# A change to a kernel

A Trainium2 kernel in raw Bass. Each change is traced through the code before it is run; then its result is given, and at the end why.

## The inputs

From the reference program:

~~~python
kernel_name = 'mk_audio_tower_d1_tok_audfeat512_r4_9bf9b0'
~~~

The reference program's inputs, by name, type and shape:

~~~text
x: float32 [32, 256, 64]
L0_tok_kernel: float32 [9, 64, 128]
L0_tok_bias: float32 [128]
L0_attn_in_proj_w: float32 [128, 644]
L0_attn_conv_w: float32 [384, 1, 4]
L0_attn_conv_b: float32 [384]
L0_attn_dt_bias: float32 [4]
L0_attn_A_log: float32 [4]
L0_attn_D_skip: float32 [4]
L0_attn_norm_w: float32 [256]
L0_attn_out_proj_w: float32 [256, 128]
L0_ffn_ln_in_g: float32 [128]
L0_ffn_ln_in_b: float32 [128]
L0_ffn_router_w: float32 [128, 16]
L0_ffn_router_b: float32 [16]
L0_ffn_ew1: float32 [16, 128, 512]
L0_ffn_eb1: float32 [16, 512]
L0_ffn_ew2: float32 [16, 512, 128]
L0_ffn_eb2: float32 [16, 128]
L0_ffn_sw1: float32 [128, 256]
L0_ffn_sb1: float32 [256]
L0_ffn_sw2: float32 [256, 128]
L0_ffn_sb2: float32 [128]
L0_ffn_ff_ln_g: float32 [128]
L0_ffn_ff_ln_b: float32 [128]
L0_ffn_ff_w1: float32 [128, 512]
L0_ffn_ff_b1: float32 [512]
L0_ffn_ff_w2: float32 [512, 128]
L0_ffn_ff_b2: float32 [128]
~~~

## The kernel

This version passes the check below. Parts that the changes do not touch are left out, as marked.

~~~python
import concourse.bass as bass
from concourse import mybir
from collections import namedtuple
from contextlib import ExitStack
Unit = namedtuple("Unit", "u n q")
def rounds(eng, first, last, turn, stops):
    at = first
    for r in sorted(stops) + [last]:
        if r > at:
            with eng.Fori(at, r) as i:
                turn(i)
        if r in stops:
# ... lines 13 to 53 left out
def later(eng, counter, value):
    if not isinstance(value, int) or value > 0:
        eng.wait_ge(counter, value)
def audio_tower(nc, x2, tok_kernel, tok_bias, in_proj, conv_w, conv_b, dt_bias, A_log, D_skip, norm_w,
# ... lines 58 to 66 left out
    SEQS, LIN, CIN, TAPS = 32, 256, 64, 9
    L = LIN - TAPS + 1
    F = 128
    CH = L // 2
    UNITS = SEQS // 2
    NCH = 2 * SEQS
    UT = 2 * L
    NH, HD, NS = 4, 64, 64
# ... lines 75 to 77 left out
    E, DH, DSH = 16, 512, 256
# ... lines 79 to 83 left out
    T = SEQS * L
    BLK = 128
    NBLK = (2 * T) // BLK + E - 1
    CAP = (T // BLK + 1) * BLK
# ... lines 88 to 93 left out
    GROUPS = [range(u, u + 2) for u in range(0, UNITS - 2, 2)] + [range(u, u + 1) for u in (UNITS - 2, UNITS - 1)]
# ... lines 95 to 101 left out
    NFIRST = 8 * FIRST_ROUNDS + 3
# ... lines 103 to 108 stand in the diff
            return ctx.enter_context(nc.sbuf_tensor(name, shape, dt))
        def sem(name):
            return ctx.enter_context(nc.semaphore(name))
        ident = sb("ident", [128, 128])
        ones_col = sb("ones_col", [128, 1])
# ... lines 114 to 120 stand in the diff
        tokb = sb("tokb", [CH, F])
# ... lines 122 to 125 left out
        a_log = sb("a_log", [CH, NH])
        a_neg = sb("a_neg", [CH, 4, NH])
        d_col = sb("d_col", [128, 2])
# ... lines 129 to 164 left out
        ve3 = sb("ve3", [CH, 4])
        rs3 = sb("rs3", [CH, 4])
# ... lines 167 to 177 left out
        Hb = h_all[0:CH, :]
        MOE = moe_all[0:CH, :]
        LG = sb("LG", [CH, NCH * E])
        ARENA = 31480
        arena_at = nc.sbuf_base
        arena = sb("arena", [128, ARENA])
        pos = [0]
        def take(parts, *shape):
            n = 1
            for k in shape:
                n *= k
            v = arena[0:parts, pos[0]:pos[0] + n]
            pos[0] += n
            assert pos[0] <= ARENA, pos[0]
            if len(shape) == 2:
                v = v.rearrange("p (a b) -> p a b", b=shape[1])
            if len(shape) == 3:
                v = v.rearrange("p (a b c) -> p a b c", b=shape[1], c=shape[2])
            return v
# ... lines 197 to 209 left out
        def take_pair(name, shape):
# ... lines 211 to 214 left out
            for part in ("hi", "lo"):
                pos[0] += pos[0] % 8 and 8 - pos[0] % 8
                pair.append(nc.alloc_sbuf_tensor_at(f"{name}_{part}", shape, mybir.dt.float32r,
                                                    offset=arena_at + 4 * pos[0]))
                pos[0] += n
# ... lines 220 to 226 stand in the diff
        x_all = early(128, 2 * SEQS, CIN)
# ... lines 228 to 234 left out
        band = early(128, 4, CH)
# ... lines 236 to 239 left out
        iota_i = early(128, E).bitcast(i32)
# ... lines 241 to 253 stand in the diff
        st = take(CH, 4, 6)
# ... lines 255 to 266 left out
        factor = take(CH, 16, NK)
# ... lines 268 to 280 stand in the diff
        v_t = take(CH, 4 * F)
        v_b_at = pos[0]
# ... lines 283 to 307 left out
        pos[0] = tables_at
# ... lines 309 to 325 left out
        pos[0] = routed_at - E * (EW + DH)
# ... lines 327 to 332 left out
        pos[0] = 0
# ... lines 334 to 339 left out
        pos[0] = 0
        GY = [take(CH, 8, F) for _ in range(2)]
# ... lines 342 to 347 left out
        rest2 = take(CH, 4 * F)
        pos[0] = staged_at
        w_f1r = take_pair("w_f1r", [128, DH])
        w_f1s = take(128, DH)
        psum = ctx.enter_context(nc.psum_tensor("psum", [128, 8, 512], fp32))
        chain_count = {}
        def link(eng, counter, ins):
            chain_count[counter.name] = chain_count.get(counter.name, 0) + 1
            ins.then_inc(counter, 1)
            eng.wait_ge(counter, chain_count[counter.name])
        XPARTS = 4
        ld_x = [sem(f"ld_x{n}") for n in range(XPARTS)]
        ld_tok = sem("ld_tok")
        ld_bias = sem("ld_bias")
        ld_proj = sem("ld_proj")
# ... lines 363 to 370 stand in the diff
        row_squares_ready = sem("row_squares_ready")
        windows_ready = sem("windows_ready")
        wsq_ready = sem("wsq_ready")
        ident_ready = sem("ident_ready")
        consts_ready = sem("consts_ready")
        states_ready = sem("states_ready")
        warm = sem("warm")
        scale_ready = sem("scale_ready")
        splits_ready = sem("splits_ready")
        wnorm_ready = sem("wnorm_ready")
# ... lines 381 to 387 stand in the diff
        def parts_at(t):
            return {0: [1], 1: [2, 3]}.get(t, [])
        def rows(v, parts):
# ... lines 391 to 397 stand in the diff
                 "lg_ready up_psum up_used ffn_scaled down_psum moe_ready staged mask_ready ranks_psum "
                 "slots_ready idx_ready seen_ready total_psum tail_ready entry_ready entry_psum "
                 "diff_ready gate_ready late_load first_load tails_filled counted table_ready")
# ... lines 401 to 406 stand in the diff
        def at(t, lag):
# ... lines 408 to 416 left out
        def rows_of(u):
            return slice(4 * F * u, 4 * F * (u + 1))
        XROW, EOFF, FOFF = 0, 256, 512
        names = "xT_psum hT_ready w1_ready up_psum eh_ready down_psum yo_ready"
# ... lines 421 to 428 stand in the diff
        with nc.Block() as block:
            x2t = x2.rearrange("(n p) c -> p n c", p=128)
            @block.sync
            def _(sp):
                def load(u):
                    later(sp, S.xT_psum, u - 1)
                    sp.dma_start(xin[u % 2], x2t[:, 4 * u:4 * u + 4, :]).then_inc(x_in[u % 2], 16)
# ... lines 436 to 467 left out
                sp.wait_ge(zeros_ready, 1)
# ... lines 469 to 476 stand in the diff
                    sp.dma_start(w1v[:, e0:e1, DH + NF:EW], rows(eb2[e0:e1].rearrange("e f -> (e f)"), 128)
                                 .rearrange("p o (e f) -> p (o e) f", f=F)).then_inc(loaded, 16)
                sp.wait_ge(S.ip_ready, 4 * UNITS)
                sp.wait_ge(S.pd_ready, UNITS)
# ... lines 481 to 489 stand in the diff
                def rows_in(t):
# ... lines 491 to 493 left out
                def fill(e):
# ... lines 495 to 551 left out
            def _(pe):
# ... lines 553 to 604 left out
                def dt_projection(b, t):
# ... lines 606 to 611 stand in the diff
# ... lines 612 to 614 left out
                def bc_projection(b):
                    later(pe, S.ip_used, 4 * b)
                    product(psum[:, 3, 0:UT], [v[:, 512:640] for v in w_in2],
                            [v[:, :, PADL:] for v in hnT2[b % 2]], True, True).then_inc(S.bc_psum, 1)
                def projection(b, k, d):
# ... lines 620 to 628 left out
                    if k == 3:
                        pe.wait_ge(S.ip_used, 4 * b + 3)
                        if d is not None:
                            pe.wait_ge(S.up_used, 2 * d + 2)
# ... lines 633 to 636 left out
                    else:
                        for w in range(KC):
                            last = product(o, [v[:, w, part * 128:(part + 1) * 128] for v in w_tap2],
                                           [v[:, :, w:w + L] for v in hnT2[b % 2]], w == 0, w == KC - 1)
# ... lines 641 to 647 stand in the diff
                            last = nc.tensor.transpose(psum[0:CH, 5 + col // 512,
                                                            col % 512:col % 512 + 128],
                                                       XT[b % 2][:, k, j * CH:(j + 1) * CH], ident[:, :])
                    last.then_inc(S.px_ready, 1)
                def scores(c, n):
                    w = 2 * c + n
                    if n == 0:
                        later(pe, S.ms_ready, c)
                    else:
                        pe.wait_ge(S.m_ready, w)
                    pe.wait_ge(S.bct_ready, c + 1)
                    t0 = n * L
                    nc.tensor.matmul(psum[0:CH, 4, 0:L], BT[c % 2][:, t0:t0 + CH], CT[c % 2][:, t0:t0 + L],
                                     start=True, stop=True)
# ... lines 662 to 684 stand in the diff
# ... lines 685 to 687 left out
# ... lines 688 to 697 stand in the diff
# ... lines 698 to 704 left out
                    last.then_inc(S.po_ready, 1)
                def row_sums(c):
                    pe.wait_ge(S.sq_summed, c + 1)
# ... lines 708 to 714 stand in the diff
# ... lines 715 to 735 left out
                def shared_up(d, b):
# ... lines 737 to 740 left out
                    for k in range(2):
                        nc.tensor.matmul(psum[:, 2 + k, 0:UT], w_s1[:, k * 128:(k + 1) * 128], hhT,
                                         start=True, stop=True).then_inc(S.up_psum, 1)
                def shared_down(d, a, b):
                    if d == 0:
                        pe.wait_ge(S.ffn_scaled, 1)
                    pe.wait_ge(S.up_used, 2 * d + 2)
                    if a is not None:
                        pe.wait_ge(S.tanh_done, a + 1)
                    elif b is not None:
                        pe.wait_ge(S.dtu_ready, b + 1)
# ... lines 752 to 757 stand in the diff
                                                    SH[:, k, j * CH:(j + 1) * CH], w_s2[:, k, :],
                                                    start=(k == 0), stop=(k == 1))
                    last.then_inc(S.down_psum, 1)
# ... lines 761 to 787 left out
                for t in range(STEPS):
                    a, b, c, d = at(t, 0), at(t, 1), at(t, 2), at(t, 3)
                    m = routed(t)
# ... lines 791 to 797 stand in the diff
                    if a is not None: conv(a, b)
                    if d is not None: hh_transposes(d, a, t)
# ... lines 800 to 812 stand in the diff
# ... lines 813 to 892 left out
            def _(act):
# ... lines 894 to 898 left out
                def convT_copy(a):
                    act.wait_ge(S.convT_psum, a + 1)
                    later(act, S.conv_done, a)
                    nc.scalar.activation(cT, psum[:, 1, 0:UT], ACT.Copy).then_inc(S.cT_ready, 1)
                def tanh(a):
                    act.wait_ge(S.conv_done, a + 1)
                    if a % 4 == 0:
                        act.wait_ge(scale_ready, a // 4 + 1)
                    later(act, S.biased, a)
                    for j in range(4):
                        last = nc.scalar.activation(v_t[:, j * F:(j + 1) * F], psum[0:CH, 1, j * F:(j + 1) * F],
                                                    ACT.Tanh, scale=scale[:, 4 * a + j:4 * a + j + 1])
                    last.then_inc(S.tanh_done, 1)
                def relu(a):
                    act.wait_ge(S.biased, a + 1)
                    nc.scalar.activation(Hb[:, rows_of(a)], v_b, ACT.Relu).then_inc(S.h_ready, 1)
# ... lines 915 to 930 left out
                def hnT_copy(a):
                    act.wait_ge(S.hnT_psum, a + 1)
                    later(act, S.ip_ready, 4 * (a - 1))
                    nc.scalar.activation(hnT2[a % 2][0][:, :, PADL:],
                                         psum[:, 0, 0:UT].rearrange("p (b t) -> p b t", b=2),
                                         ACT.Copy).then_inc(S.hn_hi_ready, 1)
                def silu(b, k):
# ... lines 938 to 943 stand in the diff
# ... lines 944 to 947 left out
                def bc_begin(b):
                    act.wait_ge(S.bc_psum, b + 1)
                    later(act, S.bct_ready, b)
                    nc.scalar.activation(bc_sum.rearrange("p b t -> p (b t)"), psum[:, 3, 0:UT], ACT.Identity,
                                         scale=cw_bc[:, KC - 1:KC], bias=cb[:, 2:3]).then_inc(S.bc_begun, 1)
                def bc_silu(b):
                    act.wait_ge(S.bc_used, b + 1)
                    i = bc_sum.rearrange("p b t -> p (b t)")
                    nc.scalar.activation(BT[b % 2], i[0:64, :], ACT.Silu)
# ... lines 957 to 965 stand in the diff
# ... lines 966 to 969 left out
                def stage(d):
# ... lines 971 to 973 left out
                    nc.scalar.activation(x_st[d % NXS][0:CH, :, :, F].bitcast(i32).rearrange("p j k -> p (j k)"),
# ... lines 975 to 980 stand in the diff
                        act.wait_ge(S.up_psum, 2 * d + k + 1)
                        nc.scalar.activation(SH[:, k, :], psum[:, 2 + k, 0:UT], ACT.Silu,
                                             bias=b_s1[:, k:k + 1]).then_inc(S.up_used, 1)
# ... lines 984 to 998 left out
                for t in range(STEPS):
# ... lines 1000 to 1016 left out
# ... lines 1017 to 1027 stand in the diff
                    if d is not None: shared_silu(d)
# ... lines 1029 to 1033 left out
                def act_up(t):
                    act.wait_ge(X.up_psum, t.u + 1)
# ... lines 1036 to 1059 left out
                def last_silu(u):
                    later(act, D.down_psum, u - 1)
                    for k in range(NF):
                        act.wait_ge(D.up_psum, 4 * u + k + 1)
                        nc.scalar.activation(FH[u % 2][:, k, :], psum[:, 1 + k, 0:UT], ACT.Silu,
                                             bias=b_f1[:, k:k + 1]).then_inc(D.up_used, 1)
                act.wait_ge(D.w_parts, 1)
                nc.scalar.activation(w_f1r[0][:, :], w_f1s, ACT.Copy).then_inc(D.w_parts, 1)
                act.wait_ge(D.bias_parts, 2)
# ... lines 1069 to 1072 left out
            @block.gpsimd
# ... lines 1074 to 1080 stand in the diff
                    for c in range(2):
                        v = band[:, 2 * j + c, :]
# ... lines 1083 to 1089 stand in the diff
                        last = nc.gpsimd.affine_select(out=v, in_=v, compare_op=ALU.is_ge, fill=0.0,
                                                       base=TAPS - 1 - 128 * j + CH * c,
                                                       pattern=[[1, CH]], channel_multiplier=-1)
# ... lines 1093 to 1098 left out
                nc.gpsimd.memset(ones_col[:, :], 1.0)
# ... lines 1100 to 1118 stand in the diff
                def wnorm_of(n):
                    pool.wait_ge(wsq_ready, n + 1)
                    nc.gpsimd.tensor_tensor(wnorm[:, part_of(n)], wsq[:, part_of(n)],
                                            half[0:CH, :].to_broadcast([CH, NCH // XPARTS]), ALU.pow)\
# ... lines 1123 to 1134 stand in the diff
                    pool.wait_ge(S.tanh_done, a + 1)
# ... lines 1136 to 1140 left out
                def exp_of(b):
                    pool.wait_ge(S.nab_ready, b + 1)
                    nc.gpsimd.tensor_tensor(ee, euler[0:CH, :], nab, ALU.pow).then_inc(S.exp_ready, 1)
                def rstd_of(a):
# ... lines 1145 to 1148 left out
                    link(pool, S.pool_link, nc.gpsimd.tensor_tensor(rstd, ve, minus_half[0:CH, 0:4], ALU.pow))
# ... lines 1150 to 1168 stand in the diff
                    pool.wait_ge(S.ms_ready, c + 1)
                    nc.gpsimd.tensor_tensor(rr, ms, minus_half[0:CH, 0:4], ALU.pow).then_inc(S.rr_ready, 1)
# ... lines 1171 to 1181 left out
                def scatter(u, js):
# ... lines 1183 to 1188 left out
                    for j in js:
                        for k in range(2):
                            col = 8 * (u - GROUPS[g][0]) + 2 * j + k
# ... lines 1192 to 1196 left out
                for t in range(STEPS):
                    a, b, c, u, v = at(t, 0), at(t, 1), at(t, 2), at(t, 5), at(t, 6)
# ... lines 1199 to 1207 stand in the diff
                    if c == UNITS - 1: scatter(UNITS - 4, (0, 1))
# ... lines 1209 to 1225 left out
                streamed(pool, rows_out, NBLK, 8, {c: lambda c=c: scatter(UNITS - 1, (c,)) for c in range(4)})
# ... lines 1227 to 1239 stand in the diff
                                            b_f2[:, :].unsqueeze(1).broadcast_to([CH, 4, F]), ALU.add)\
                        .then_inc(D.rest_ready, 1)
# ... lines 1242 to 1245 left out
            def _(dve):
# ... lines 1247 to 1259 left out
                def stats(a):
                    dve.wait_ge(S.h_ready, a + 1)
                    later(dve, S.rstd_ready, a)
                    for j in range(4):
                        last = V.bn_stats(st[:, j, :], Hb[:, 4 * F * a + j * F:4 * F * a + (j + 1) * F])
                    own(last)
                    V.memset(wait_carrier[:, :], 0.0)
                    for j in range(4):
                        last = V.bn_aggr(mv[:, j, :], st[:, j, :])
                    last.then_inc(S.stats_ready, 1)
                def dt_first(b):
                    dve.wait_ge(S.pd_ready, b + 1)
                    ins = V.tensor_tensor(uu.rearrange("p (j h) -> p j h", h=NH),
                                          psum[0:CH, 1, :].rearrange("p (j n) -> p j n", n=128)
                                          [:, :, 124:128],
                                          dtb[:, :].unsqueeze(1).broadcast_to([CH, 4, NH]), ALU.add)
# ... lines 1276 to 1281 stand in the diff
                    dve.wait_ge(S.exp_ready, b + 1)
# ... lines 1283 to 1293 left out
                def bc_taps(b):
# ... lines 1295 to 1302 left out
                    last.then_inc(S.bc_used, 1)
                def x_scale(b):
                    dve.wait_ge(S.px_ready, b + 1)
                    dve.wait_ge(S.dt_ready, b + 1)
                    later(dve, S.y_psum, 2 * b)
                    V.tensor_tensor(Xd.rearrange("p j (h d) -> p (j h) d", d=HD),
# ... lines 1309 to 1349 stand in the diff
                    V.tensor_scalar(ms, psum[0:CH, 4, 480:484], 1.0 / DI, EPS, ALU.mult, ALU.add)\
                        .then_inc(S.ms_ready, 1)
                def residual(c):
                    dve.wait_ge(S.rr_ready, c + 1)
                    dve.wait_ge(S.po_ready, c + 1)
# ... lines 1355 to 1496 left out
                def table(n):
                    first, size = (0, 128) if n == 1 else (NFIRST, NBLK - NFIRST)
                    dve.wait_ge(S.entry_psum, n)
                    V.tensor_copy(TABLE[:, :].rearrange("p (k n) -> p k n", n=256)[:, :, first:first + size],
                                  psum[0:1, 1, 0:384].rearrange("p (k n) -> p k n", n=128)[:, :, 0:size])\
# ... lines 1502 to 1512 stand in the diff
                V.memset(factor[:, :, 0:1], 0.0)
# ... lines 1514 to 1534 left out
                for t in range(STEPS):
                    a, b, c, d = at(t, 0), at(t, 1), at(t, 2), at(t, 3)
                    if t == 3:
                        dve.wait_ge(ld_ffn, 16 * 15)
                        V.tensor_scalar(b_s2[:, :], b_s2[:, :], 0.25, None, ALU.mult)
# ... lines 1540 to 1554 stand in the diff
                    if d is not None: logits(d)
                    if t == COUNT_AT:
                        dve.wait_ge(S.bct_ready, UNITS)
                        count(1)
                    if m is not None: slots(m)
# ... lines 1560 to 1565 stand in the diff
# ... lines 1566 to 1614 left out
                V.tensor_scalar(w_f1s, w_f1[:, :], fg[:, 0:1], None, ALU.mult).then_inc(D.w_parts, 1)
                dve.wait_ge(D.bias_parts, 1)
                V.tensor_tensor(b_f1[:, :], b_f1[:, :], psum[:, 7, 0:NF], ALU.add).then_inc(D.bias_parts, 1)
                dve.wait_ge(D.w_parts, 2)
# ... lines 1619 to 1625 stand in the diff
                    later(dve, D.fh_ready, u - 1)
                    g = mo[u % 2]
                    for j in range(4):
                        ins = V.scalar_tensor_tensor(g[:, j, :], GY[u % 2][:, 2 * j, :],
# ... lines 1630 to 1632 left out
                    for j in range(4):
                        ins = V.scalar_tensor_tensor(g[:, j, :], GY[u % 2][:, 2 * j + 1, :],
# ... lines 1635 to 1639 left out
                    for j in range(4):
                        ins = V.bn_stats(st3[:, j, :], g[:, j, :])
                    last(ins)
                    V.memset(wait_carrier[:, :], 0.0)
                    for j in range(4):
                        ins = V.bn_aggr(mv3[:, j, :], st3[:, j, :])
# ... lines 1646 to 1694 left out
~~~

## The check

Each version is built for the chip and then run in the instruction-level simulator with its race detector on. The run must end, and the outputs must be finite and agree with the reference within bounds. A version can fail by a data race, a semaphore race, a deadlock, NaN or inf, wrong values, a read of memory that it has not written, or a refusal by the build. The simulator fills memory that was never written with NaN and refuses most reads of bytes that still belong to an earlier tile. The race detector takes semaphore waits and drains, with what follows from them, as order. Queue order serves between TensorE's matmuls and transposes, except in the row-tile case below; on another engine it does not order a compute instruction's write after an earlier compute instruction's read, whatever the distance. It also counts as data races, when nothing orders them, two engines on one PSUM bank and 32-partition quadrant, reads included; two matmuls from different row tiles of one tiling mode into one bank and quadrant; and two Pool instructions in which different Q7 cores both read or both write the same 16 partitions, the cores being counted from each operand's start partition. A wait on an engine's compute instruction covers its earlier compute instructions. Most reads of SBUF or PSUM bytes last written under another tensor's name are refused, padding included.

## Change 1, to the kernel above

~~~diff
--- before.py
+++ after.py
@@ -103,6 +103,7 @@
     FILL_ROUND = 2
     x_slots = nc.dram_tensor("x_slots", (SLOTS, F + 1), fp32, kind="Internal").ap()
     y_tokens = nc.dram_tensor("y_tokens", (CH * 2 * NCH, F), fp32, kind="Internal").ap()
+    dec_rows_of = nc.dram_tensor("dec_rows_of", (2, 2, 12, CH), fp32, kind="Internal").ap()
     ctx = ExitStack()
     with ctx:
         def sb(name, shape, dt=fp32):
@@ -114,7 +115,6 @@
         minus_half = sb("minus_half", [128, 8])
         euler = sb("euler", [128, 16])
         eps_row = sb("eps_row", [128, 4])
-        keep = sb("keep", [CH, 4 * NH])
         wait_carrier = sb("wait_carrier", [1, 1])
         warm_in = sb("warm_in", [1, 1])
         warm_out = sb("warm_out", [1, 1])
@@ -220,7 +220,6 @@
                 assert pos[0] <= ARENA, pos[0]
             return pair
         pos[0] = 0
-        diag2 = take(CH, 2, L)
         w_out = take(128, 2, F)
         persist_end = pos[0]
         early = rows_for(moe_all, 0)
@@ -241,13 +240,10 @@
         iota_r = early(128, E).bitcast(i32)
         iota_b = early(128, 1).bitcast(i32)
         pos[0] = persist_end
-        L0 = take(CH, NH, L)
-        L1 = take(CH, NH, CH)
-        M0 = take(CH, NH, L)
-        M1 = take(CH, NH, CH)
-        Tg = take(128, 2, UT)
+        DB = [take(CH, 12, CH) for _ in range(2)]
+        M = take(CH, 3, NH, CH)
         Yg = take(128, 2, UT)
-        Sq = take(128, 2, UT)
+        diag8 = take(CH, 8, CH)
         Xd = take(CH, 4, DI)
         dt = [take(CH, 4 * NH) for _ in range(2)]
         dec = [take(CH, 4, NH) for _ in range(2)]
@@ -268,13 +264,15 @@
         coef = take(CH, 16, NK)
         series = take(CH, 16, NK)
         dA = nab
-        ee2 = take(CH, 16)
+        pos[0] += 16
         free_at_gate = pos[0]
         Z, XT, BT, CT = [None] * 2, [None] * 2, [None] * 2, [None] * 2
+        dec_st = [None] * 2
         for q in (1, 0):
             free_early_at = pos[0]
             Z[q] = take(128, 2, UT)
             XT[q] = take(128, 2, UT)
+            dec_st[q] = arena[64:80, pos[0]:pos[0] + 2 * CH].rearrange("p (k t) -> p k t", t=CH)
             BT[q] = take(64, UT)
             CT[q] = take(64, UT)
         xin = [take(128, 4, 128) for _ in range(2)]
@@ -363,8 +361,6 @@
         ld_ssm = sem("ld_ssm")
         ld_ffn = sem("ld_ffn")
         zeros_ready = sem("zeros_ready")
-        pool_step = sem("pool_step")
-        dve_step = sem("dve_step")
         pool_turns = sem("pool_turns")
         bands_ready = sem("bands_ready")
         squares_ready = sem("squares_ready")
@@ -381,7 +377,6 @@
         folded = sem("folded")
         tokw_padded = sem("tokw_padded")
         hi_ready = sem("hi_ready")
-        a_ready = sem("a_ready")
         splits = [(tokw, [v[:, :, :] for v in tokw2]), (w_in, [v[:, :] for v in w_in2]), (w_tap, [v[:, :, :] for v in w_tap2])]
         def part_of(n):
             return slice(n * NCH // XPARTS, (n + 1) * NCH // XPARTS)
@@ -391,7 +386,7 @@
             return v.rearrange("(a n) -> a n", a=1).partition_broadcast(parts) if len(v.shape) == 1 else v
         names = ("x_in0 x_in1 xT_psum hn_hi_ready xT_ready x_hi_ready convT_psum cT_ready conv_done tanh_done biased h_ready "
                  "stats_ready rstd_ready hn_ready hnT_psum hnT_ready pd_ready dtu_ready ip_ready ip_used "
-                 "bc_psum bc_begun bc_used bct_ready nab_ready exp_ready dt_ready dec_ready px_ready xd_ready g_ready pb_ready scan_done "
+                 "bc_psum bc_begun bc_used bct_ready nab_ready exp_ready dt_ready dec_ready px_ready xd_ready g_ready dect_psum dect_copied cum_ready dec_stored db_here0 db_here1 scan_done "
                  "m_ready y_psum t_ready yg_ready sq_ready sq_summed po_ready pr_ready ms_ready rr_ready "
                  "po_used dve_link pool_link "
                  "spare_filled st_zeroed ve8_ready rs8_ready xst_ready hhT_psum hhT_ready lg_psum "
@@ -401,6 +396,7 @@
         s = {n: sem("a_" + n) for n in names.split()}
         S = namedtuple("S", s)(**s)
         x_in = (S.x_in0, S.x_in1)
+        db_here = (S.db_here0, S.db_here1)
         scattered = [sem(f"scattered{q}") for q in range(NXS)]
         chunks = (("x", 0, 2), ("x", 1, 2), ("z", 0, 3), ("z", 1, 3))
         STEPS = UNITS + 6
@@ -421,8 +417,8 @@
         X = namedtuple("X", names)(*[sem("x_" + n) for n in names.split()])
         x_here = [sem(f"x_here{q}") for q in range(8)]
         y_stored = [sem(f"y_stored{q}") for q in range(8)]
-        names = ("y0 y1 mixed ve_ready pow_done rs_ready fh_ready fhT_psum fh_hi fhT_ready "
-                 "up_psum up_used down_psum rest_ready out_ready st0 st1 dve_own pool_own w_parts bias_parts")
+        names = ("y0 y1 mixed ve_ready rs_ready fh_ready fhT_psum fh_hi fhT_ready "
+                 "up_psum up_used down_psum rest_ready out_ready st0 st1 w_parts bias_parts")
         D = namedtuple("D", names)(*[sem("d_" + n) for n in names.split()])
         y_here = (D.y0, D.y1)
         stored = (D.st0, D.st1)
@@ -469,8 +465,26 @@
                 for n in range(SPARE):
                     sp.dma_start(x_slots[E * CAP + n * BLK:E * CAP + (n + 1) * BLK, :], zero_src[:, :])\
                         .then_inc(S.spare_filled, 16)
-                for u in range(2, UNITS):
-                    load(u)
+                def decays_out(b):
+                    sp.wait_ge(S.cum_ready, b + 1)
+                    for n in range(2):
+                        later(sp, db_here[n], 16 * (b - 1))
+                    for n in range(2):
+                        sp.dma_start(dec_rows_of[b % 2, n, 0:8, :], dec_st[b % 2][8 * n:8 * n + 8, 0, :])\
+                            .then_inc(S.dec_stored, 16)
+                        sp.dma_start(dec_rows_of[b % 2, n, 8:12, :], dec_st[b % 2][8 * n + 4:8 * n + 8, 1, :])\
+                            .then_inc(S.dec_stored, 16)
+                def decays_in(b):
+                    sp.wait_ge(S.dec_stored, 64 * (b + 1))
+                    for n in range(2):
+                        later(sp, S.m_ready, 2 * (b - 1) + n + 1)
+                        sp.dma_start(DB[n].rearrange("p r t -> p (r t)"),
+                                     rows(dec_rows_of[b % 2, n].rearrange("r t -> (r t)"), CH)
+                                     .rearrange("p o t -> p (o t)"))\
+                            .then_inc(db_here[n], 16)
+                for t in range(UNITS + 1):
+                    if t + 2 < UNITS: load(t + 2)
+                    if t >= 1: decays_out(t - 1); decays_in(t - 1)
                 w1v = w1.rearrange("p (e h) -> p e h", e=E)
                 def first_layers(e0, e1, loaded):
                     sp.dma_start(w1v[:, e0:e1, 0:DH], ew1[e0:e1].rearrange("e d h -> d e h")).then_inc(loaded, 16)
@@ -481,9 +495,9 @@
                 sp.dma_start(w2.rearrange("p (n d) -> p n d", d=F),
                              ew2.rearrange("e h d -> (e h) d").rearrange("(n p) d -> p n d", p=128))\
                     .then_inc(S.late_load, 16)
-                sp.wait_ge(S.yg_ready, 2 * UNITS - 2)
+                sp.wait_ge(S.pr_ready, UNITS - 1)
                 first_layers(LATE, E, S.late_load)
-                sp.wait_ge(S.yg_ready, 2 * UNITS)
+                sp.wait_ge(S.pr_ready, UNITS)
                 first_layers(LAST_FREE, LATE, S.late_load)
                 sp.wait_ge(S.po_used, UNITS)
                 first_layers(0, LAST_FREE, S.first_load)
@@ -606,6 +620,7 @@
                     pe.wait_ge(S.hnT_ready, b + 1)
                     pe.wait_ge(S.tanh_done, b + 1)
                     later(pe, S.moe_ready, t - 3)
+                    later(pe, S.dect_copied, b)
                     for j in range(4):
                         t0 = PADL + CH * (j % 2)
                         last = product(psum[0:CH, 1, 128 * j:128 * j + 128],
@@ -641,7 +656,7 @@
                     last.then_inc(S.ip_ready, 1)
                 def x_rows(b):
                     pe.wait_ge(S.ip_used, 4 * b + 2)
-                    later(pe, S.scan_done, 2 * b)
+                    later(pe, S.xd_ready, b)
                     for j in range(4):
                         for k in range(2):
                             col = j * DI + k * 128
@@ -662,23 +677,16 @@
                     nc.tensor.matmul(psum[0:CH, 4, L:L + CH], BT[c % 2][:, t0 + CH:t0 + L],
                                      CT[c % 2][:, t0 + CH:t0 + L], start=True, stop=True)\
                         .then_inc(S.g_ready, 1)
-                def decays(c, n):
-                    w = 2 * c + n
-                    if n == 0:
-                        pe.wait_ge(S.xd_ready, c + 1)
-                        pe.wait_ge(S.dec_ready, c + 1)
-                    else:
-                        pe.wait_ge(S.scan_done, w)
-                    for h in range(NH):
-                        for k in range(2):
-                            col = (h % 2) * L + k * CH
-                            last = nc.tensor.transpose(psum[0:CH, 5 + h // 2, col:col + CH],
-                                                       dec[c % 2][:, 2 * n + k, h:h + 1].to_broadcast([CH, CH]),
-                                                       ident[0:CH, 0:CH])
-                    last.then_inc(S.pb_ready, 1)
+                def dec_rows(b, a):
+                    pe.wait_ge(S.dec_ready, b + 1)
+                    if a is not None:
+                        pe.wait_ge(S.tanh_done, a + 1)
+                    nc.tensor.transpose(psum[0:16, 1, 0:CH], dec[b % 2].rearrange("p j h -> p (j h)"),
+                                        ident[0:CH, 0:CH]).then_inc(S.dect_psum, 1)
                 def mix(c, n):
                     w = 2 * c + n
                     pe.wait_ge(S.m_ready, w + 1)
+                    pe.wait_ge(S.xd_ready, c + 1)
                     if w == 0:
                         pe.wait_ge(wsq_ready, XPARTS)
                     if n == 0:
@@ -688,10 +696,10 @@
                     for h in range(NH):
                         p, k = (h % 2) * 64, h // 2
                         o = psum[p:p + 64, 7, k * L:(k + 1) * L]
-                        nc.tensor.matmul(o, Xd[:, 2 * n, h * HD:(h + 1) * HD], M0[:, h, :],
+                        nc.tensor.matmul(o, Xd[:, 2 * n, h * HD:(h + 1) * HD], M[:, 0:2, h, :],
                                          start=True, stop=False)
                         last = nc.tensor.matmul(o[:, CH:L], Xd[:, 2 * n + 1, h * HD:(h + 1) * HD],
-                                                M1[:, h, :], start=False, stop=True)
+                                                M[:, 2, h, :], start=False, stop=True)
                     last.then_inc(S.y_psum, 1)
                 def output(c):
                     pe.wait_ge(S.yg_ready, 2 * c + 2)
@@ -708,7 +716,7 @@
                     pe.wait_ge(S.m_ready, 2 * c + 2)
                     for j in range(4):
                         last = nc.tensor.matmul(psum[0:CH, 4, 480 + j:481 + j],
-                                                Sq[:, 0, j * CH:(j + 1) * CH], ones_col[:, :],
+                                                XT[c % 2][:, 0, j * CH:(j + 1) * CH], ones_col[:, :],
                                                 start=True, stop=True)
                     last.then_inc(S.pr_ready, 1)
                 def hh_transposes(d, a, t):
@@ -752,6 +760,8 @@
                     else:
                         later(pe, S.moe_ready, d)
                         pe.wait_ge(S.table_ready, 1)
+                    if b is not None:
+                        pe.wait_ge(S.dect_copied, b + 1)
                     for j in range(4):
                         for k in range(2):
                             last = nc.tensor.matmul(psum[0:CH, 1, j * F:(j + 1) * F],
@@ -791,7 +801,7 @@
                     if b == 0:
                         pe.wait_ge(splits_ready, 3)
                         pe.wait_ge(consts_ready, 1)
-                    if c is not None: decays(c, 0); scores(c, 0)
+                    if c is not None: scores(c, 0)
                     if b is not None: dt_projection(b, t); bc_projection(b)
                     if a is not None: x_transposes(a)
                     if b is not None: projection(b, 0, d)
@@ -800,13 +810,14 @@
                     if c is not None: mix(c, 0)
                     if a is not None: conv_rows(a)
                     for n in parts_at(t): windows(n)
-                    if c is not None: scores(c, 1); decays(c, 1)
+                    if c is not None: scores(c, 1)
                     if m is not None: ranks(m, d)
                     if t == COUNT_AT:
                         pe.wait_ge(S.hhT_ready, d + 1)
                         pe.wait_ge(S.lg_ready, d)
                         counts(FULL_GROUPS)
                     if d is not None: logits(d)
+                    if b is not None: dec_rows(b, a)
                     if b is not None: projection(b, 1, None); projection(b, 2, None); x_rows(b)
                     if t == COUNT_AT + 1:
                         pe.wait_ge(S.moe_ready, d)
@@ -938,6 +949,7 @@
                     act.wait_ge(S.ip_ready, 4 * b + k + 1)
                     if k == 0:
                         later(act, S.yg_ready, 2 * (b - 1))
+                        later(act, S.pr_ready, b - 1)
                     what, part, bank = chunks[k]
                     i = psum[:, bank, 0:UT]
                     if what == "z":
@@ -957,9 +969,7 @@
                     nc.scalar.activation(CT[b % 2], i[64:128, :], ACT.Silu).then_inc(S.bct_ready, 1)
                 def square(c, n):
                     act.wait_ge(S.yg_ready, 2 * c + n + 1)
-                    if n == 0:
-                        later(act, S.pr_ready, c)
-                    nc.scalar.activation(Sq[:, :, n * L:(n + 1) * L], Yg[:, :, n * L:(n + 1) * L],
+                    nc.scalar.activation(XT[c % 2][:, :, n * L:(n + 1) * L], Yg[:, :, n * L:(n + 1) * L],
                                          ACT.Square).then_inc(S.sq_ready, 1)
                 def hhT_copy(d):
                     if d == 0:
@@ -975,6 +985,12 @@
                                          row_ids[:, 8 * d:8 * d + 8], ACT.Copy)
                     nc.scalar.activation(x_st[d % NXS][0:CH, :, 1, 0:F], x_st[d % NXS][0:CH, :, 0, 0:F],
                                          ACT.Copy).then_inc(S.staged, 1)
+                def dec_copy(b):
+                    act.wait_ge(S.dect_psum, b + 1)
+                    later(act, S.dec_stored, 64 * (b - 1))
+                    nc.scalar.activation(dec_st[b % 2][:, 1, :], psum[0:16, 1, 0:CH], ACT.Copy)
+                    nc.scalar.activation(dec_st[b % 2][:, 0, 1:], psum[0:16, 1, 1:CH], ACT.Copy)\
+                        .then_inc(S.dect_copied, 1)
                 def shared_silu(d):
                     later(act, S.down_psum, d)
                     for k in range(2):
@@ -1017,11 +1033,13 @@
                     if d is not None: normed(d)
                     if b is not None: silu(b, 0)
                     if d is not None: stage(d)
+                    if a is not None: convT_copy(a)
                     if b is not None: bc_silu(b)
-                    if a is not None: convT_copy(a)
                     if d is not None: hhT_copy(d)
-                    if a is not None: tanh(a); relu(a)
+                    if a is not None: tanh(a)
                     for n in parts_at(t): squares(n)
+                    if b is not None: dec_copy(b)
+                    if a is not None: relu(a)
                     if b is not None: silu(b, 1)
                     if c is not None: square(c, 0)
                     if b is not None: silu(b, 2)
@@ -1074,7 +1092,7 @@
             def _(pool):
                 nc.gpsimd.memset(ident[:, :], 0.0)
                 nc.gpsimd.memset(half[:, :], 0.5)
-                link(pool, pool_step, nc.gpsimd.memset(band, 1.0))
+                link(pool, S.pool_link, nc.gpsimd.memset(band, 1.0))
                 nc.gpsimd.affine_select(out=ident[:, :], in_=ident[:, :], compare_op=ALU.not_equal, fill=1.0, base=0,
                                         pattern=[[-1, 128]], channel_multiplier=1).then_inc(ident_ready, 1)
                 for j in range(2):
@@ -1083,7 +1101,7 @@
                         last = nc.gpsimd.affine_select(out=v, in_=v, compare_op=ALU.is_ge, fill=0.0,
                                                        base=128 * j - CH * c, pattern=[[-1, CH]],
                                                        channel_multiplier=1)
-                link(pool, pool_step, last)
+                link(pool, S.pool_link, last)
                 for j in range(2):
                     for c in range(2):
                         v = band[:, 2 * j + c, :]
@@ -1100,19 +1118,18 @@
                 for q in range(3):
                     nc.gpsimd.memset(idx[q][:, :], NO_ROW)
                 nc.gpsimd.memset(ones_sq[:, :], 1.0)
-                nc.gpsimd.memset(diag2, 0.0)
+                nc.gpsimd.memset(diag8, 0.0)
                 nc.gpsimd.memset(tri[:, :], 0.0)
-                link(pool, pool_step, nc.gpsimd.iota(iota_i, pattern=[[-1, E]], base=E, channel_multiplier=0))
+                link(pool, S.pool_link, nc.gpsimd.iota(iota_i, pattern=[[-1, E]], base=E, channel_multiplier=0))
                 nc.gpsimd.tensor_copy(rev_iota[:, :], iota_i)
-                link(pool, pool_step, nc.gpsimd.iota(iota_r, pattern=[[CAP, E]], base=0, channel_multiplier=0))
+                link(pool, S.pool_link, nc.gpsimd.iota(iota_r, pattern=[[CAP, E]], base=0, channel_multiplier=0))
                 nc.gpsimd.tensor_copy(region[:, :], iota_r)
-                link(pool, pool_step, nc.gpsimd.iota(iota_b, pattern=[[128, 1]], base=0,
+                link(pool, S.pool_link, nc.gpsimd.iota(iota_b, pattern=[[128, 1]], base=0,
                                                      channel_multiplier=1))
                 nc.gpsimd.tensor_copy(block_no[:, :], iota_b)
                 nc.gpsimd.iota(row_ids[:, :], pattern=[[1, 2 * NCH]], base=0, channel_multiplier=2 * NCH)
-                nc.gpsimd.affine_select(out=diag2[:, :, 0:CH], in_=diag2[:, :, 0:CH],
-                                        compare_op=ALU.not_equal, fill=1.0, base=0,
-                                        pattern=[[0, 2], [-1, CH]], channel_multiplier=1)
+                nc.gpsimd.affine_select(out=diag8, in_=diag8, compare_op=ALU.not_equal, fill=1.0, base=0,
+                                        pattern=[[0, 8], [-1, CH]], channel_multiplier=1)
                 nc.gpsimd.affine_select(out=tri[:, :], in_=tri[:, :], compare_op=ALU.is_ge, fill=1.0,
                                         base=0, pattern=[[-1, CH]], channel_multiplier=1).then_inc(consts_ready, 1)
                 pool.wait_ge(consts_ready, 1)
@@ -1123,12 +1140,12 @@
                         .then_inc(wnorm_ready, 1)
                 wnorm_of(0)
                 pool.wait_ge(ld_ssm, 16 * 8)
-                link(pool, pool_step, nc.gpsimd.tensor_tensor(a_neg[:, 0, :], euler[0:CH, 0:NH], a_log[:, :],
+                link(pool, S.pool_link, nc.gpsimd.tensor_tensor(a_neg[:, 0, :], euler[0:CH, 0:NH], a_log[:, :],
                                                               ALU.pow))
                 for j in range(3, -1, -1):
                     last = nc.gpsimd.tensor_scalar(a_neg[:, j, :], a_neg[:, 0, :], -1.0, 0.0,
                                                    ALU.mult, ALU.add)
-                link(pool, pool_step, last)
+                link(pool, S.pool_link, last)
                 pool.wait_ge(ld_bias, 16)
                 last_slot = pool.to_reg(SLOTS - 1)
                 def add_bias(a):
@@ -1150,19 +1167,16 @@
                     nc.gpsimd.tensor_tensor(nmn[:, :], neg[:, :], rstd, ALU.mult).then_inc(S.rstd_ready, 1)
                 def decay_of(b):
                     pool.wait_ge(S.dt_ready, b + 1)
-                    later(pool, S.pb_ready, 2 * (b - 1))
+                    later(pool, S.dect_psum, b - 1)
                     link(pool, S.pool_link, nc.gpsimd.tensor_tensor(
                         dA, dt[b % 2], a_neg[:, :, :].rearrange("p j h -> p (j h)"), ALU.mult))
-                    link(pool, S.pool_link, nc.gpsimd.tensor_tensor(ee2, euler[0:CH, :], dA, ALU.pow))
-                    nc.gpsimd.tensor_tensor(dec[b % 2].rearrange("p j h -> p (j h)"), ee2, keep[:, :],
-                                            ALU.mult).then_inc(S.dec_ready, 1)
+                    nc.gpsimd.tensor_tensor(dec[b % 2].rearrange("p j h -> p (j h)"), euler[0:CH, :], dA, ALU.pow)\
+                        .then_inc(S.dec_ready, 1)
                 def gate(c, n):
                     pool.wait_ge(S.t_ready, 2 * c + n + 1)
                     if n == 0:
                         pool.wait_ge(S.ip_used, 4 * c + 4)
-                        later(pool, S.po_ready, c)
-                        later(pool, S.sq_ready, 2 * c)
-                    nc.gpsimd.tensor_tensor(Yg[:, :, n * L:(n + 1) * L], Tg[:, :, n * L:(n + 1) * L],
+                    nc.gpsimd.tensor_tensor(Yg[:, :, n * L:(n + 1) * L], Yg[:, :, n * L:(n + 1) * L],
                                             Z[c % 2][:, :, n * L:(n + 1) * L], ALU.mult)\
                         .then_inc(S.yg_ready, 1)
                 def rr_of(c):
@@ -1199,9 +1213,9 @@
                     early = u is not None and u < UNITS - 5
                     if b is not None: exp_of(b)
                     if v is not None and v < UNITS - 5: scatter(v, (2, 3))
+                    if b is not None: decay_of(b)
                     if a is not None: add_bias(a)
                     if c is not None: gate(c, 0)
-                    if b is not None: decay_of(b)
                     if a is not None: rstd_of(a)
                     for n in parts_at(t): wnorm_of(n)
                     if c is not None: gate(c, 1)
@@ -1227,13 +1241,13 @@
                 def rstd_last(u):
                     pool.wait_ge(D.ve_ready, u + 1)
                     later(pool, D.fh_ready, u)
-                    link(pool, D.pow_done, nc.gpsimd.tensor_tensor(rs3[:, :], ve3[:, :], minus_half[0:CH, 0:4],
+                    link(pool, S.pool_link, nc.gpsimd.tensor_tensor(rs3[:, :], ve3[:, :], minus_half[0:CH, 0:4],
                                                                    ALU.pow))
                     nc.gpsimd.tensor_tensor(nm3[:, :], neg3[:, :], rs3[:, :], ALU.mult).then_inc(D.rs_ready, 1)
                 def rest_of(u):
                     pool.wait_ge(D.mixed, u + 1)
                     later(pool, D.out_ready, u - 3)
-                    link(pool, D.pool_own, nc.gpsimd.tensor_tensor(rest2, Hb[:, rows_of(u)],
+                    link(pool, S.pool_link, nc.gpsimd.tensor_tensor(rest2, Hb[:, rows_of(u)],
                                                                    mo[u % 2].rearrange("p j f -> p (j f)"), ALU.add))
                     nc.gpsimd.tensor_tensor(rest[u % 4].rearrange("p (j f) -> p j f", f=F),
                                             rest2.rearrange("p (j f) -> p j f", f=F),
@@ -1276,6 +1290,7 @@
                     ins.then_inc(S.dtu_ready, 1)
                     dve.wait_ge(S.dtu_ready, b + 1)
                     later(dve, S.exp_ready, b)
+                    later(dve, S.dec_ready, b)
                     V.scalar_tensor_tensor(nab, uu, -1.0, uu, ALU.mult, ALU.min)\
                         .then_inc(S.nab_ready, 1)
                 def dt_rest(b):
@@ -1309,41 +1324,42 @@
                                     psum[0:CH, 5:7, :].rearrange("p k (g d) -> p (k g) d", d=HD),
                                     dt[b % 2].unsqueeze(2).broadcast_to([CH, 4 * NH, HD]),
                                     ALU.mult).then_inc(S.xd_ready, 1)
-                def long_scans(c, n):
-                    dve.wait_ge(S.pb_ready, 2 * c + n + 1)
-                    for g in range(2):
-                        V.tensor_tensor_scan(
-                            L0.rearrange("p h t -> p (h t)")[:, g * 2 * L:(g + 1) * 2 * L],
-                            psum[0:CH, 5 + g, 0:2 * L], diag2.rearrange("p h t -> p (h t)"),
-                            0.0, ALU.mult, ALU.add)
-                def short_scans(c, n):
-                    for h in range(NH):
-                        col = (h % 2) * L + CH
-                        last = V.tensor_tensor_scan(L1[:, h, :], psum[0:CH, 5 + h // 2, col:col + CH],
-                                                    ident[0:CH, 0:CH], 0.0, ALU.mult, ALU.add)
-                    last.then_inc(S.scan_done, 1)
+                def scans(c, n):
+                    dve.wait_ge(db_here[n], 16 * (c + 1))
+                    o = DB[n][:, 0:8, :].rearrange("p r t -> p (r t)")
+                    V.tensor_tensor_scan(o, o, diag8.rearrange("p r t -> p (r t)"), 0.0, ALU.mult, ALU.add)\
+                        .then_inc(S.scan_done, 1)
                 def decayed_scores(c, n):
                     w = 2 * c + n
                     dve.wait_ge(S.scan_done, w + 1)
                     dve.wait_ge(S.g_ready, w + 1)
                     later(dve, S.y_psum, w)
-                    V.tensor_tensor(M0, L0, psum[0:CH, 4, 0:L].unsqueeze(1).broadcast_to([CH, NH, L]),
-                                    ALU.mult)
-                    V.tensor_tensor(M1, L1, psum[0:CH, 4, L:L + CH].unsqueeze(1)
-                                    .broadcast_to([CH, NH, CH]), ALU.mult).then_inc(S.m_ready, 1)
+                    G = psum[0:CH, 4, 0:3 * CH].rearrange("p (k t) -> p k t", t=CH)
+                    V.tensor_tensor(M[:, 0:3:2, :, :], DB[n][:, 0:8, :].rearrange("p (k h) t -> p k h t", h=NH),
+                                    G[:, 0:3:2, :].unsqueeze(2).broadcast_to([CH, 2, NH, CH]), ALU.mult)
+                    for h in range(NH):
+                        last = V.scalar_tensor_tensor(M[:, 1, h, :], G[:, 1, :], DB[n][:, h, CH - 1:CH],
+                                                      DB[n][:, 8 + h, :], ALU.mult, ALU.mult)
+                    last.then_inc(S.m_ready, 1)
+                def cum_decays(b):
+                    dve.wait_ge(S.dect_copied, b + 1)
+                    v = dec_st[b % 2][:, 1, :]
+                    V.tensor_tensor_scan(v, v, ones_col[64:80, :].to_broadcast([16, CH]), 1.0, ALU.mult, ALU.mult)\
+                        .then_inc(S.cum_ready, 1)
                 def skip_add(c, n):
                     w = 2 * c + n
                     dve.wait_ge(S.y_psum, w + 1)
                     if n == 0:
-                        later(dve, S.yg_ready, 2 * c)
+                        later(dve, S.po_ready, c)
+                        later(dve, S.sq_ready, 2 * c)
                     for k in range(2):
                         last = V.scalar_tensor_tensor(
-                            Tg[:, k, n * L:(n + 1) * L], XT[c % 2][:, k, n * L:(n + 1) * L], d_col[:, k:k + 1],
+                            Yg[:, k, n * L:(n + 1) * L], XT[c % 2][:, k, n * L:(n + 1) * L], d_col[:, k:k + 1],
                             psum[:, 7, k * L:(k + 1) * L], ALU.mult, ALU.add)
                     last.then_inc(S.t_ready, 1)
                 def sum_squares(c):
                     dve.wait_ge(S.sq_ready, 2 * c + 2)
-                    V.tensor_tensor(Sq[:, 0, :], Sq[:, 0, :], Sq[:, 1, :], ALU.add)\
+                    V.tensor_tensor(XT[c % 2][:, 0, :], XT[c % 2][:, 0, :], XT[c % 2][:, 1, :], ALU.add)\
                         .then_inc(S.sq_summed, 1)
                 def mean_squares(c):
                     dve.wait_ge(S.pr_ready, c + 1)
@@ -1502,11 +1518,11 @@
                         .then_inc(S.table_ready, 1)
                 V.memset(warm_in[:, :], 0.0).then_inc(warm, 1)
                 V.memset(tokw[64:128, 4, :], 0.0).then_inc(tokw_padded, 1)
-                V.memset(keep[:, :], 1.0)
                 V.memset(seen[:, :], 0.0)
                 V.memset(seen16[:, :], 0.0)
-                link(dve, dve_step, V.memset(wait_carrier[:, :], 0.0))
-                V.memset(keep[0:1, :].rearrange("p (b c h) -> p b c h", b=2, c=2)[:, :, 0, :], 0.0)
+                link(dve, S.dve_link, V.memset(wait_carrier[:, :], 0.0))
+                for q in range(2):
+                    V.memset(dec_st[q][:, 0, 0:1], 0.0)
                 for q in range(2):
                     for part in hnT2[q]:
                         V.memset(part[:, :, 0:PADL].bitcast(fp32), 0.0)
@@ -1540,15 +1556,14 @@
                         V.tensor_scalar(w_s2[:, :, :], w_s2[:, :, :], 0.25, None, ALU.mult)\
                             .then_inc(S.ffn_scaled, 1)
                     m = routed(t)
-                    if c is not None: long_scans(c, 0)
+                    if c is not None: scans(c, 0)
                     if b is not None: dt_first(b)
                     if a: x_rest(a)
-                    if c is not None: short_scans(c, 0); decayed_scores(c, 0)
+                    if c is not None: decayed_scores(c, 0)
                     if t == COUNT_AT + 1: full_blocks()
                     if b is not None: bc_taps(b)
                     if b is not None: dt_rest(b)
-                    if c is not None: skip_add(c, 0); long_scans(c, 1); short_scans(c, 1); decayed_scores(c, 1)
-                    if a is not None: stats(a)
+                    if c is not None: scans(c, 1); skip_add(c, 0); decayed_scores(c, 1)
                     for n in parts_at(t): row_squares(n); window_squares(n)
                     for n in parts_at(t - 1): scale_of(n)
                     if t == 1: dve.wait_ge(consts_ready, 1)
@@ -1560,6 +1575,8 @@
                     if t == COUNT_AT + 1: table(1)
                     for n in chosen(t): choose(n, ("first",))
                     if d == UNITS - 1: choose(len(GROUPS) - 1, ("first", "second")); slots(len(GROUPS) - 1)
+                    if b is not None: cum_decays(b)
+                    if a is not None: stats(a)
                     if c is not None: skip_add(c, 1)
                     if b is not None: x_scale(b)
                     if d is not None: shared_out(d)
@@ -1619,7 +1636,7 @@
                 V.tensor_tensor(w_f1r[1][:, :], w_f1s, w_f1r[0][:, :].bitcast(fp32), ALU.subtract)\
                     .then_inc(D.w_parts, 1)
                 def last(ins):
-                    link(dve, D.dve_own, ins)
+                    link(dve, S.dve_link, ins)
                 def mixture(u):
                     dve.wait_ge(y_here[u % 2], 32 * (u // 2 + 1))
                     later(dve, D.rest_ready, u - 1)
~~~

### Trace

1. Hunks in order.
- `dec_rows_of` (2, 2, 12, CH) is added in DRAM; `keep` goes.
- `diag2`, `L0`, `L1`, `M0`, `M1`, `Tg`, `Sq` and `ee2` go; `DB`, `M`, `diag8` and `dec_st` come. `dec_st` sits on partitions 64:80 of the arena.
- Semaphores `pool_step`, `dve_step`, `a_ready`, `pb_ready`, `pow_done`, `dve_own`, `pool_own` go; `dect_psum`, `dect_copied`, `cum_ready`, `dec_stored`, `db_here0/1` come.
- Sync: `decays_out` and `decays_in` are interleaved with `load`; weight loads wait on `pr_ready`.
- PE: `decays` becomes `dec_rows` in bank 1; `mix` reads `M`; `x_rows` waits `xd_ready`; `row_sums` reads `XT`; `shared_down` waits `dect_copied`.
- ACT: squares go into `XT`; `dec_copy` is new; `convT_copy` and `relu` move.
- Pool: `diag8`, a shorter `decay_of` that runs earlier, an in-place `gate`, and links on `pool_link`.
- DVE: `scans`, a new `decayed_scores`, `cum_decays`, `skip_add` into `Yg`, `stats` later.

2. Space. CH = 124, L = 248, UT = 496. Removed: diag2 496, L0 992, L1 496, M0 992, M1 496, Tg 992, Sq 992, in all 5456 words. Added: DB 2976, M 1488, diag8 992, in all 5456. `Xd` starts at 6704 before and after. `pos[0] += 16` replaces `ee2`. Nothing above moves. Semaphores: seven fewer, six more.

3. `dec_st[q]` takes 248 columns from the place where `BT[q] = take(64, UT)` starts. BT and CT hold partitions 0:64, `dec_st` holds 64:80, so they are disjoint.

4. Meaning of the scan. Row 4j+h of the transpose is dec for chunk j = 2n+k, head h, so `8 * n : 8 * n + 8` is (k, h). Slot 0 has element 0 zeroed by the DVE memset, and `dec_copy` writes only `[:, 0, 1:]`. The scan over 8·124 elements resets at each row start and adds 1 at t = s: the product of decays from s+1 to t. Slot 1 scanned by `mult, mult` from 1.0 gives cumulative products including element 0; rows 8:12 take k = 1. The cross block is G[:,1] · DB[h, CH-1] · DB[8+h], which is (decay from s to the end of chunk 0) times (decay to t in chunk 1). Columns 0:248 of G are chunk 0 against both halves, 248:372 chunk 1 against itself. `M[:, 0:2, h, :]` is then 248 columns and `M[:, 2, h, :]` the last 124. Values agree with the old form.

5. Operand rules. `M[:, 0:3:2]` with G broadcast needs three free dims; the Trainium skill's page on DVE scalar operands gives tensor_tensor three 3-D patterns. Each DVE instruction has at most one PSUM tensor input. `ones_col[64:80, :]` and `dec_st` start in the same quadrant. ACT from partitions 0:16 to 64:80 resembles the CT copy from 64:128 to 0:64.

6. DRAM round trip. b=0: out after `cum_ready` 1, four DMAs bring `dec_stored` to 64; in waits 64, then `db_here[n]` reaches 16. b=2: out waits `db_here` 16, which b=0's read of slot 0 has finished; ACT waits `dec_stored` 64 before rewriting `dec_st[0]`. Can b=1's increments fill that count early? They are issued only after Sync has passed the full 64. b=15: `dec_stored` 1024, `m_ready` 30. Every wait is at a full count, as the Trainium skill's DMA page demands.

7. DB reuse. `decays_in(b)` n waits `m_ready` 2(b-1)+n+1, posted by the last reader of DB[n] for unit b-1. `scans(c, n)` waits 16(c+1), and `decayed_scores` waits `scan_done` w+1, so the DVE read after write is waited. The M write waits `y_psum` w.

8. Bank 1. `dec_rows(b, a)` waits `dec_ready`, which follows `dt_ready` and hence DVE's read in `dt_first`, and waits `tanh_done` a+1, ACT's last read. The next writers are `shared_down` (waits `dect_copied` b+1) and `dt_projection(b+1)` (waits `dect_copied` b+1). Could the entry matmul for `table(1)` collide at COUNT_AT+1? `count` waits `bct_ready` UNITS, so COUNT_AT is at least 16 and at COUNT_AT+1 no b remains. `shared_down` had no wait for ranks or logits, which suggests that those use other banks; their lines are left out.

9. XT and Yg. `square(c, n)` overwrites half n of XT after `yg_ready`, which follows `skip_add(c, n)`; the x_rows reads are older through `px_ready`, `xd_ready`, `mix`. `silu(b, 0)` waits `pr_ready` b-1, the row sums of b-2. `skip_add(c, 0)` waits `po_ready` c and `sq_ready` 2c, covering PE, ACT and Pool readers of both halves. The waits removed from `gate` are thereby moved rather than lost.

10. nab. `decay_of` reads dA = nab in its pow, as before; `dt_first(b)` gained `later(dve, S.dec_ready, b)`. `dec[b % 2]` waits `dect_psum` b-1, the transpose of b-2.

11. Banks 5 and 6: only x_rows writes there among the printed lines, and `xd_ready` b closes the previous read. The bank of `output` is left out.

12. Deadlock at t=2. Sync has run `decays_in(0)` in its t=1 trip: `load(3)` needs `xT_psum` 2, posted at PE step 1. DVE: scans(0,0), dt_first(1), decayed_scores, bc_taps, dt_rest. Pool: exp_of, decay_of, add_bias. ACT: tanh(2), then dec_copy(1), then relu(2). PE: dec_rows(1) after tanh(2) and decay_of(1). DVE: cum_decays(1), then stats(2), which needs relu(2). No edge points back. `stats` now stands before `skip_add(c, 1)`, and Pool has `rstd_of(a)` before `gate(c, 1)`, the same order. At t=16, a is None and the tanh wait is dropped. `shared_down` needs `dec_rows` ahead of it on PE; its call is left out, though it must follow the bank's other work in the step. `silu(b, 0)` follows `normed(d)`, which needs the residual of that unit, so `pr_ready` b-1 is already due.

13. Startup. `diag8` and the `dec_st` zeros are written at setup in space after `persist_end`, where `diag2` lay before it. Might hidden staging overlap them? The lines between are left out. DB, at 256 onward, is first written after `cum_ready` 1, behind row_squares and the windows at t=1, so older use of those columns is ordered. `diag8`'s memset precedes linked iotas and its affine_select. `cum_decays(0)` comes after `if t == 1: dve.wait_ge(consts_ready, 1)`, so ones_col is ordered.

14. Late loads. `pr_ready` UNITS-1 follows the last read of XT[0] by row_sums, and UNITS that of XT[1]; Z reads are older through `yg_ready`. Links on `pool_link` and `dve_link` count by name in `chain_count`, each printed use on one engine.

15. Weighing. No printed line shows a fault. The riskiest new access is the bank 1 transpose, closed by `tanh_done` before it and `dect_copied` after it. The remaining doubt is hidden overlays at setup and hidden call positions. The forecast is a pass.

Verdict before the run: it passes the check (chance of passing: 79 in 100).

### Result

The version passed the check. It also gave the right result on a Trainium2 chip.

## Why change 1 passed

A near version failed with a data race:

~~~text
RaceCondition: Single-core race (core 0)
WRITE(arena) without proper synchronization with prior op WRITE(arena) that updates a_late_load to 32, but this WRITE only waited on a_late_load >= 0. The prior op is SDMA packets on HWDGE queue of SP (qSPDynamicHW) engines 0,1,2,3,4,5,6,7,8,9,10,11,12,13,14,15 (#161 on engine 0).
Prior Instruction I-338 :  SP DMACopy wait:S[a_yg_ready]>=30 out=[dt.float32@arena_set+11826:[[31480, 128], [644, 7], [1, 512]]] in=[dt.float32@in_ew1_set+589824:[[512, 128], [65536, 7], [1, 512]]] queue=qSPDynamicHW mode=Copy oob_is_err=True cce_op=AluOpType.bypass single_packet=False ant_dge_precooked=True  update:S[a_late_load]+=16
[cut]
~~~

From that version to this one:

~~~diff
--- before.py
+++ after.py
@@ -496,7 +496,7 @@
                              ew2.rearrange("e h d -> (e h) d").rearrange("(n p) d -> p n d", p=128))\
                     .then_inc(S.late_load, 16)
-                sp.wait_ge(S.yg_ready, 2 * UNITS - 2)
+                sp.wait_ge(S.pr_ready, UNITS - 1)
                 first_layers(LATE, E, S.late_load)
-                sp.wait_ge(S.yg_ready, 2 * UNITS)
+                sp.wait_ge(S.pr_ready, UNITS)
                 first_layers(LAST_FREE, LATE, S.late_load)
                 sp.wait_ge(S.po_used, UNITS)
~~~

Unit squares now go into `XT[c % 2]`. `square` waits for `yg_ready` and then writes, `sum_squares` adds in place, and `row_sums` reads `XT` as the matmul operand. So XT stays in use after the gate has finished. Sync later loads expert weights over that space.

`sp.wait_ge(S.pr_ready, UNITS - 1)` holds the first load until 15 row sums are done, the last being unit 14 in `XT[0]`. `sp.wait_ge(S.pr_ready, UNITS)` does the same for unit 15 in `XT[1]`. The chain is `sq_ready`, `sq_summed`, `pr_ready`. It also covers the Pool reads of Z behind `yg_ready`.

The near version waited for `yg_ready` at 2 * 16 - 2 = 30, which only proves that unit 14 is gated. The message names that DMA: `wait:S[a_yg_ready]>=30`, seven experts from `in_ew1_set+589824` (589824 / 65536 = 9). A later arena write had waited only on `a_late_load >= 0`. The message does not name that writer; it is likely the square or sum of squares of unit 14 in `XT[0]`. The rule is from the message and the stated check: a queue's place in the code orders nothing across engines, so a wait must cover the last user of the bytes.

The trace in hindsight. The forecast was right. Step 14 decided it: `pr_ready` UNITS-1 and UNITS follow the row sums of `XT[0]` and `XT[1]`; step 9 supplies the `square` writes behind them. The last step named the bank 1 transpose as riskiest, and its two waits do close it, but the near version broke at the weight loads. Steps 8, 11, 12, 13 and 15 leaned on left-out lines: the banks of ranks, logits and `output`, where `shared_down` is called, and the setup overlays. The pass settles these for the checker, and the chip run gave the right result.

To carry over. When a change moves scratch data into a buffer whose space is later reloaded by DMA, recheck the reload's wait: it must follow the new last write and read of those bytes, here `pr_ready` instead of `yg_ready`.
